# A change to a kernel

A Trainium2 kernel in raw Bass. Each change is traced through the code before it is run; then its result is given, and at the end why.

## The inputs

The reference program's inputs, by name, type and shape:

~~~text
x: float32 [2, 512, 512]
ctx_768: float32 [2, 8192, 384]
L0_xattn_Wq: float32 [512, 512]
L0_xattn_bq: float32 [512]
L0_xattn_Wk: float32 [384, 512]
L0_xattn_bk: float32 [512]
L0_xattn_Wv: float32 [384, 512]
L0_xattn_bv: float32 [512]
L0_xattn_W1: float32 [512, 1024]
L0_xattn_b1: float32 [1024]
L0_xattn_W2: float32 [1024, 512]
L0_xattn_b2: float32 [512]
L0_attn_ln1_g: float32 [512]
L0_attn_ln1_b: float32 [512]
L0_attn_ln2_g: float32 [512]
L0_attn_ln2_b: float32 [512]
L0_attn_rms_w: float32 [512]
L0_attn_in_proj_w: float32 [512, 1024]
L0_attn_conv_w: float32 [512, 4]
L0_attn_conv_b: float32 [512]
L0_attn_x_proj_w: float32 [512, 96]
L0_attn_dt_proj_w: float32 [64, 512]
L0_attn_dt_proj_b: float32 [512]
L0_attn_A_log: float32 [512, 16]
L0_attn_D_param: float32 [512]
L0_attn_out_proj_w: float32 [512, 512]
L0_attn_ffn_w1: float32 [512, 2048]
L0_attn_ffn_b1: float32 [2048]
L0_attn_ffn_w2: float32 [2048, 512]
L0_attn_ffn_b2: float32 [512]
L0_ffn_W_fc: float32 [2048, 512]
L0_ffn_b_fc: float32 [2048]
L0_ffn_A_fc: float32 [16, 512]
L0_ffn_B_fc: float32 [2048, 16]
L0_ffn_W_proj: float32 [512, 2048]
L0_ffn_b_proj: float32 [512]
L0_ffn_A_proj: float32 [16, 2048]
L0_ffn_B_proj: float32 [512, 16]
~~~

## The kernel

This version passes the check below. Parts that the changes do not touch are left out, as marked.

~~~python
from contextlib import ExitStack
import numpy as np
import concourse.bass as bass
from concourse import mybir
P = 128
F32 = mybir.dt.float32
F32R = mybir.dt.float32r
ALU = mybir.AluOpType
ACT = mybir.ActivationFunctionType
AX = mybir.AxisListType
NB = 2
NTOK = 512
NT = NTOK // P
D = 512
KD = D // P
# ... lines 16 to 21 left out
NG = NH // HG
# ... lines 23 to 29 left out
F1 = 2 * D
F2 = 4 * D
NS = 16
RK = 64
TAPS = 4
# ... lines 35 to 113 left out
    _seen[side_bank(_x)] = _x
FREED = {x: sum(y[0] == x[0] for y in list(SIDE_POS)[:n + 1]) for x, n in SIDE_POS.items()}
S_STEP = 2
S_SLOTS = 4
S_PER = NS // S_STEP
# ... lines 119 to 129 stand in the diff
MIX_0 = S_ALL + 2
LN2_0 = MIX_0 + 1
TURN_2 = LN2_0 + NT
# ... lines 133 to 154 stand in the diff
     + stage(1, "ffn2") + stage(0, "fc") + stage(0, "lora2") + stage(0, "proj")[:3] + stage(1, "ln3_T")
     + stage(0, "proj")[3:] + stage(1, "lora1") + stage(1, "fc") + stage(1, "lora2") + stage(1, "proj"))]
UNIT_BANK, UNIT_NTH, READY_AT = {}, {}, {}
_used, _signalled = [0] * 8, [0] * 8
for _banks, _units in SEGMENTS:
    for _n, _x in enumerate(_units):
        _k = _banks[_n % len(_banks)]
        UNIT_BANK[_x], UNIT_NTH[_x] = _k, _used[_k]
        _used[_k] += 1
        if _x[1] != "ssm":
            _signalled[_k] += 1
            READY_AT[_x] = _signalled[_k]
K = 1024
def emit(nc, t_in, out):
    with ExitStack() as ctx:
        def sem(name):
            return ctx.enter_context(nc.semaphore(name))
        def sb(name, shape, dt=F32, c=ctx):
            return c.enter_context(nc.sbuf_tensor(name, shape, dt))
        q_rows = nc.dram_tensor("q_rows", (2, P, KD, NTOK), F32, kind="Internal").ap()
        o_rows = nc.dram_tensor("o_rows", (NB, P, NH * NT, HE), F32, kind="Internal").ap()
        bc_rows = nc.dram_tensor("bc_rows", (NB, 2, NS * NTOK), F32, kind="Internal").ap()
# ... lines 177 to 192 left out
        s_var = [sem(f"s_var{b}") for b in range(NB)]
        s_std = [sem(f"s_std{b}") for b in range(NB)]
        s_ready = [sem(f"s_ready{i}") for i in range(8)]
        s_free = [sem(f"s_free{i}") for i in range(8)]
        s_norm = [sem(f"s_norm{b}") for b in range(NB)]
# ... lines 198 to 202 left out
        s_oload = [sem(f"s_oload{b}") for b in range(NB)]
# ... lines 204 to 222 left out
        s_xr = [sem(f"s_xr{b}") for b in range(NB)]
        s_sb = sem("s_sb")
        s_exp = sem("s_exp")
        s_pv = sem("s_pv")
        s_sum = sem("s_sum")
        s_den = sem("s_den")
        s_w = {n: sem(f"s_w_{n}") for n in ("bv", "w1", "w2", "m1b", "in", "outp", "m2s", "m3b", "row", "lora")}
# ... lines 230 to 235 stand in the diff
        s_bcst = sem("s_bcst")
        s_bc = [sem(f"s_bc{i}") for i in range(2)]
        s_abs = sem("s_abs")
        s_ln = sem("s_ln")
        s_delta = sem("s_delta")
# ... lines 241 to 248 left out
        ps = ctx.enter_context(nc.psum_tensor("ps", [P, 8, 512], F32))
        ident = sb("ident", [P, P])
        ones = sb("ones", [P, HD])
        cols = sb("cols", [P, 96])
        stats = [sb(f"stats{b}", [P, NT, 6]) for b in range(NB)]
        mv = [sb(f"mv{b}", [P, NT, 2]) for b in range(NB)]
        std = [sb(f"std{b}", [P, NT]) for b in range(NB)]
        msq = [sb(f"msq{b}", [P, NT]) for b in range(NB)]
        negA = sb("negA", [P, KD, NS])
# ... lines 258 to 261 left out
        for n, k in (("bq", KD), ("bk", KD), ("b1", F1 // P), ("conv_w", KD * TAPS), ("conv_b", KD),
# ... lines 263 to 265 left out
        def col(n, i=0):
            return cols[:, COL[n][0] + i:COL[n][0] + i + 1]
        def bank(w):
            return ps[:, UNIT_BANK[w], :]
# ... lines 270 to 272 left out
        qs = sb("qs", [P, NH, NTOK], F32R, att)
# ... lines 274 to 284 left out
        xqT = sb("xqT", [P, KD, NTOK], c=qscope)
        QH = sb("QH", [P, KD, NTOK], F32R, qscope)
        QL = sb("QL", [P, KD, NTOK], F32R, qscope)
        qscope.close()
        pf = sb("pf", [P, P_SLOTS, HG * NTOK], c=att)
        psum = sb("psum", [P, 2, HG * NTOK], c=att)
        ot = sb("ot", [P, NTOK], c=att)
        dt_ = sb("dt_", [P, NTOK], c=att)
# ... lines 293 to 301 left out
        def place(name, at, shape, dt=F32):
            with ExitStack() as c:
                if at:
                    sb("below_" + name, [P, at], mybir.dt.uint8, c)
                return sb(name, shape, dt, c)
        def pair(name, at, shape, dt=F32):
            return [place(f"{name}{b}", at + 8 * K * b, shape, dt) for b in range(NB)]
        x_res = pair("x_res", 0, [P, NT, D])
        tn = pair("tn", 16 * K, [P, NT, D])
        dx = pair("dx", 16 * K, [P, KD, NTOK])
        tTl = pair("tTl", 16 * K, [P, KD, NTOK], F32R)
        tT = pair("tT", 32 * K, [P, KD, NTOK])
        hr = pair("hr", 32 * K, [P, NT, D])
        delta = pair("delta", 32 * K, [P, KD, NTOK])
        tTh = pair("tTh", 32 * K, [P, KD, NTOK], F32R)
        xa = pair("xa", 48 * K, [P, NT, D])
        lBf_s = place("lBf_s", 48 * K, [LRS, F2], F32R)
# ... lines 319 to 325 stand in the diff
        BC = place("BC", 128 * K, [P, 2, 2, S_STEP, NTOK])
        w_in = place("w_in", 144 * K, [P, KD, 2 * D])
        w_x = place("w_x", 160 * K, [P, KD, RK + 2 * NS])
        rden = place("rden", 162 * K - 512, [P, NH * NT])
        w_dt = place("w_dt", 162 * K, [RK, D])
        dbc = place("dbc", 164 * K, [RK + 2 * NS, NTOK])
# ... lines 332 to 337 stand in the diff
        m3b = place("m3b", 200 * K, [P, 2, D])
        row = place("row", 204 * K, [P, D])
        wA = place("wA", 96 * K, [P, KD * F2])
        qA = place("qA", 96 * K, [P, KD * F2], F32R)
        wB = [place("wB0", 80 * K, [P, KD * F2 // 2]), place("wB1", 128 * K, [P, KD * F2 // 2])]
        qB = [place("qB0", 80 * K, [P, KD * F2 // 2], F32R), place("qB1", 128 * K, [P, KD * F2 // 2], F32R)]
        lBf = place("lBf", 128 * K, [LRS, F2])
        lBp = place("lBp", 136 * K, [LRS, D])
        lAf = place("lAf", 138 * K, [P, KD, LR])
        lAp = place("lAp", 139 * K, [P, F2 // P, LR])
        hidH = place("hidH", 144 * K, [P, F2 // P, NTOK], F32R)
        hidLs = [place("hidL_a", 64 * K, [P, F2 // P // 2, NTOK], F32R),
                 place("hidL_b", 176 * K, [P, F2 // P // 2, NTOK], F32R)]
        lAp_s = place("lAp_s", 192 * K, [P, F2 // P, 3, 2, LR], F32R)
        lBp_s = place("lBp_s", 198 * K, [LRS, D], F32R)
        ranks = place("ranks", 200 * K, [LRS, NTOK], F32R)
        lAf_s = place("lAf_s", 202 * K, [P, KD, 3, 2, LR], F32R)
# ... lines 355 to 361 left out
        def barrier(eng, n):
            eng.drain().then_inc(s_bar, 1)
            eng.wait_ge(s_bar, 5 * (n + 1))
        def unit_ready(eng, w):
            eng.wait_ge(s_ready[UNIT_BANK[w]], READY_AT[w])
        def unit_free(eng, w):
# ... lines 368 to 373 stand in the diff
            b, p = divmod(n, PER_BATCH)
            if p < PIECES_1:
                unit_ready(eng, (b, "ffn1", PIECE * p + PIECE - 1))
            elif p < PER_BATCH - 1:
                eng.wait_ge(s_piece, b * (PIECES_1 - 1) + p - PIECES_1 + 1)
            else:
                unit_ready(eng, (b, "ffn2", NT - 1))
# ... lines 381 to 386 left out
        def side_freed(eng, x):
            eng.wait_ge({"K": s_kfree, "V": s_vfree}[x[0]], FREED[x])
        def keys_stacked(eng, g):
            eng.wait_ge(s_ks[g % NG], (g // NG + 1) * (48 * HG))
        @block.sync
        def _(sp):
            sp.dma_start(cols[:, 0:COL["eps"][0]], t_in["cols"]).then_inc(s_small, 16)
            sp.dma_start(negA[:], t_in["A_log"].rearrange("(k p) n -> p k n", p=P)).then_inc(s_small, 16)
            def load_x(b):
                sp.dma_start(xin[:], t_in["x"][b:b + 1].rearrange("b (t p) d -> p (b t) d", p=P)
                             ).then_inc(s_x, 16)
            def load_context(c, i):
                half = slice(i * CH // 2, (i + 1) * CH // 2)
                b, at = divmod(c * CH + i * (CH // 2), SEQ)
                sp.dma_start(cT[:, :, half], t_in["ctxT"][b:b + 1, :, at:at + CH // 2]
                             .rearrange("b (k p) m -> p (b k) m", p=P)).then_inc(s_ctx[i], 16)
            load_x(0)
            for name, dst in (("Wk", Wk[:]), ("Wv", Wv[:])):
                sp.dma_start(dst, t_in[name].rearrange("(k p) n -> p k n", p=P)).then_inc(s_wkv, 16)
                if name == "Wk":
                    for i in range(2):
                        load_context(0, i)
                    sp.dma_start(Wq[:], t_in["Wq"].rearrange("(k p) n -> p k n", p=P)).then_inc(s_wq, 16)
            sp.wait_ge(s_norm[0], NT)
            load_x(1)
            for g in range(NG):
                unit_emptied(sp, (0, "q", g))
# ... lines 414 to 447 left out
            for g in range(NG):
                unit_emptied(sp, (1, "q", g))
# ... lines 450 to 452 left out
            for g in range(NGT):
                more = g % NG == 1 and g // NG + 1 < NB * NCH
# ... lines 455 to 472 left out
            def load_out(b):
                sp.dma_start(oin[b][:], o_rows[b]).then_inc(s_oload[b], 16)
            def load_residual(b):
                sp.dma_start(x_res[b][:], t_in["x"][b:b + 1].rearrange("b (t p) d -> p (b t) d", p=P)
# ... lines 477 to 483 stand in the diff
            sp.dma_start(m1b[:, 0:4, :], t_in["m1b"][:, 0:4, :]).then_inc(s_w["m1b"], 16)
            sp.dma_start(w_in[:], t_in["in_proj"].rearrange("(k p) n -> p k n", p=P)).then_inc(s_w["in"], 16)
            sp.dma_start(w_x[:], t_in["x_proj"].rearrange("(k p) n -> p k n", p=P)).then_inc(s_w["m2s"], 16)
            sp.dma_start(w_dt[:], t_in["dt_proj"]).then_inc(s_w["m2s"], 16)
            load_residual(1)
            sp.dma_start(m3b[:], t_in["m3b"][:, 0:2, :]).then_inc(s_w["m3b"], 16)
            sp.dma_start(row[:].unsqueeze(1), t_in["m3b"][:, 2:3, :]).then_inc(s_w["row"], 16)
            def store_bc(b):
                unit_emptied(sp, (b, "dbc", 0))
                sp.dma_start(bc_rows[b].rearrange("a (s n) -> (a s) n", s=NS), dbc[RK:RK + 2 * NS, :]
                             ).then_inc(s_bcst, 16)
                sp.wait_ge(s_bcst, b * 16 + 16)
            def load_bc(b, q):
                n, size = b * S_PER + q, S_STEP * NTOK
# ... lines 498 to 503 left out
            def load_piece(n):
# ... lines 505 to 507 left out
                if p < PIECES_1:
                    src = t_in["ffn_w1"][:, p * PIECE * P:(p + 1) * PIECE * P]
                else:
                    src = t_in["ffn_w2"][(p - PIECES_1) * PIECE * P:(p - PIECES_1 + 1) * PIECE * P, :]
# ... lines 512 to 516 left out
            unit_ready(sp, (1, "xw2", NT - 1))
            sp.dma_start(w_out[:], t_in["out_proj"].rearrange("(k p) n -> p k n", p=P)).then_inc(s_w["outp"], 16)
# ... lines 519 to 521 left out
            unit_ready(sp, (1, "dt", KD - 1))
# ... lines 523 to 540 left out
            for name, dst in (("A_fcT", lAf), ("A_projT", lAp)):
                sp.dma_start(dst[:], t_in[name].rearrange("(k p) n -> p k n", p=P)).then_inc(s_w["lora"], 16)
            for name, dst in (("B_fcT", lBf), ("B_projT", lBp)):
                sp.dma_start(dst[:], t_in[name]).then_inc(s_w["lora"], 16)
# ... lines 545 to 553 left out
            sp.dma_start(row[:].unsqueeze(1), t_in["m3b"][:, 3:4, :]).then_inc(s_w["row"], 16)
            for b in range(NB):
                for t in range(NT):
                    sp.wait_ge(s_fin_out, b * NT + t + 1)
                    sp.dma_start(out[b, t * P:(t + 1) * P, :], x_res[b][:, t, :]).then_inc(s_out, 16)
            sp.wait_ge(s_out, NB * NT * 16)
        @block.gpsimd
        def _(pool):
            pool.memset(ident[:], 0.0).then_inc(s_ident, 1)
# ... lines 563 to 582 left out
            for run in range(RUNS):
# ... lines 584 to 588 left out
                for n in range(ADDS):
# ... lines 590 to 592 left out
                    pool.tensor_tensor(acc, before, pf[:, tile % P_SLOTS, :], ALU.add).then_inc(s_sum, 1)
# ... lines 594 to 600 left out
        def _(dve):
            dve.memset(cols[:, COL["eps"][0]:COL["eps"][0] + 1], EPS).then_inc(s_eps, 1)
            for i in range(8):
                dve.memset(stats[0][:, 0, 0:1], 0.0).then_inc(s_free[i], 1)
                dve.wait_ge(s_free[i], 1)
# ... lines 606 to 608 left out
            def link(ins):
                links[0] += 1
                ins.then_inc(s_vch, 1)
                dve.wait_ge(s_vch, links[0])
            def empties(ins, w):
                ins.then_inc(s_free[UNIT_BANK[w]], 1)
                unit_emptied(dve, w)
            roots = [0] * NB
            def spread_of(b, t, src, rms=False):
# ... lines 618 to 621 left out
                if rms:
                    link(dve.tensor_tensor(var, mean, mean, ALU.mult))
                    dve.tensor_tensor(var, variance, var, ALU.add).then_inc(s_var[b], 1)
                else:
                    dve.tensor_scalar(var, variance, 0.0, None, ALU.add).then_inc(s_var[b], 1)
# ... lines 627 to 646 left out
            def turned(b, stage, dst):
                for t in range(NT):
                    unit_ready(dve, (b, stage, t))
                    w = (b, stage, t)
                    empties(dve.tensor_copy(dst[:, :, t * P:(t + 1) * P],
                                            bank(w).rearrange("p (k n) -> p k n", k=KD)), w)
# ... lines 653 to 664 left out
            def queries(b):
                for g in range(KD):
# ... lines 667 to 673 left out
                    dve.scalar_tensor_tensor(QL[:, g, :], bank(w), col("bq", g), QH[:, g, :].bitcast(F32),
                                             ALU.add, ALU.subtract).then_inc(s_free[UNIT_BANK[w]], 1)
# ... lines 676 to 684 left out
            def empty(x):
# ... lines 686 to 699 left out
                else:
# ... lines 701 to 709 left out
                    dve.tensor_tensor(o, o, parts, ALU.add).then_inc(s_wfree, 1)
# ... lines 711 to 727 left out
            for nth, (x, pieces) in enumerate(LEAD_IN):
                if nth == 2:
                    queries(0)
                    unit_emptied(dve, (0, "q", KD - 1))
                if nth == 6:
                    turned(1, "ln_q_T", xqT)
# ... lines 734 to 745 left out
            def attended(b):
                dve.wait_ge(s_oload[b], 16)
                link(dve.reciprocal(rden[:].unsqueeze(2), oin[b][:, :, HD:HE]))
                if b == 0:
                    dve.wait_ge(s_w["bv"], 16)
                for t in range(NT):
                    o = oin[b][:].rearrange("p (h t) e -> p h t e", t=NT)[:, :, t, 0:HD]
                    r = rden[:].rearrange("p (h t) -> p h t", t=NT)[:, :, t:t + 1]
                    link(dve.tensor_tensor(tn[b][:, t, :].rearrange("p (h d) -> p h d", h=NH), o,
                                           r.broadcast_to([P, NH, HD]), ALU.mult))
                    dve.tensor_tensor(tn[b][:, t, :], tn[b][:, t, :], m1b[:, 4, :], ALU.add).then_inc(s_norm[b], 1)
            var_of = {}
            def half_norm(b, h):
                k, second = divmod(h, 2)
                if not second:
                    if k < NT:
# ... lines 762 to 768 stand in the diff
                        var_of[b, k - 1, "hr"] = spread_of(b, k - 1, hr[b], rms=True)
                else:
                    if k < NT:
                        normalise(b, k, var_of[b, k, "x"], x_res[b], xa[b])
                        var_of[b, k, "xa"] = spread_of(b, k, xa[b])
# ... lines 774 to 780 stand in the diff
                empties(dve.tensor_copy(xip[:, f, TAPS:TAPS + NTOK], bank(w)), w)
                link(dve.tensor_scalar(xc[b][:, f, :], xip[:, f, 1:1 + NTOK], col("conv_w", f * TAPS),
                                       col("conv_b", f), ALU.mult, ALU.add))
                for j in range(1, TAPS):
                    last = dve.scalar_tensor_tensor(xc[b][:, f, :], xip[:, f, 1 + j:1 + j + NTOK],
                                                    col("conv_w", f * TAPS + j), xc[b][:, f, :],
                                                    ALU.mult, ALU.add)
                    if j < TAPS - 1:
                        link(last)
                last.then_inc(s_conv, 1)
# ... lines 791 to 806 stand in the diff
                w = (b, "ssm", e)
                dve.wait_ge(s_ysum, b * S_ALL + S_ALL - KD + (e + 1))
                if e == 0:
                    unit_emptied(dve, (b, "xz", 2 * KD - 1))
                empties(dve.scalar_tensor_tensor(xc[b][:, e, :], xc[b][:, e, :], col("Dp", e), bank(w),
                                                 ALU.mult, ALU.add), w)
                dve.tensor_tensor(zs[b][:, e, :], zs[b][:, e, :], xc[b][:, e, :], ALU.mult).then_inc(s_y, 1)
            def mixed(b, t):
                if t < NT:
                    w = (b, "mix_out", t)
                    unit_ready(dve, w)
                    empties(dve.tensor_tensor(xa[b][:, t, :], xa[b][:, t, :], bank(w), ALU.add), w)
                    var_of[b, t, "mix"] = spread_of(b, t, xa[b])
                if t > 0:
                    if t == 1 and b == 0:
                        dve.wait_ge(s_w["m3b"], 16)
                    normalise(b, t - 1, var_of[b, t - 1, "mix"], xa[b], tn[b], m3b[:, 0, :], m3b[:, 1, :],
                              signal=s_norm[b])
            def inputs(j):
# ... lines 826 to 833 left out
                    dve.wait_ge(s_ysum, j - S_SLOTS + 1)
                dve.tensor_tensor(bx[:, j % S_SLOTS, :, :], BC[:, n % 2, 0, :, :],
                                  dx[b][:, e, :].unsqueeze(1).broadcast_to([P, S_STEP, NTOK]),
                                  ALU.mult).then_inc(s_bx, 1)
# ... lines 838 to 868 stand in the diff
                conv(0, f)
            take_dbc(0)
            for e in range(KD):
                step_sizes(0, e)
            inputs(0)
            for j in range(PAIRS):
# ... lines 875 to 878 left out
                for s in range(S_STEP):
                    last = dve.tensor_tensor_scan(bx[:, slot, s, :], dA[:, slot, s, :], bx[:, slot, s, :], 0.0,
                                                  ALU.mult, ALU.add)
# ... lines 882 to 888 left out
            def stack_lora(src, dst):
                for r in (0, 2):
                    g = slice(r * LR2, (r + 1) * LR2)
                    link(dve.tensor_copy(dst[g, :], src[g, :]))
                g = slice(LR2, 2 * LR2)
                link(dve.tensor_copy(dst[g, :], src[g, :]))
                link(dve.tensor_tensor(dst[g, :], src[g, :], dst[g, :].bitcast(F32), ALU.subtract))
            def split_lora(src, dst):
                hi, lo = dst[:, :, 0, 0, :], dst[:, :, 0, 1, :]
                link(dve.tensor_copy(hi, src[:]))
                link(dve.tensor_tensor(lo, src[:], hi.bitcast(F32), ALU.subtract))
                for r in (1, 2):
                    link(dve.tensor_copy(dst[:, :, r, :, :], dst[:, :, 0, :, :].bitcast(F32)))
            def largest(i, srcs):
# ... lines 903 to 908 left out
                link(last)
# ... lines 910 to 933 left out
            def fed(b):
                for t in range(NT):
                    w = (b, "ffn2", t)
                    unit_ready(dve, w)
                    if t == 0 and b == 0:
                        dve.wait_ge(s_w["row"], 16)
# ... lines 940 to 967 left out
            def finished(b, t):
                w = (b, "proj", t)
                unit_ready(dve, w)
                ins = dve.scalar_tensor_tensor(x_res[b][:, t, :], bank(w), qstat[:, 1, 2:3], x_res[b][:, t, :],
                                               ALU.mult, ALU.add)
                ins.then_inc(s_free[UNIT_BANK[w]], 1)
                unit_emptied(dve, w)
                dve.tensor_tensor(x_res[b][:, t, :], x_res[b][:, t, :], row[:], ALU.add).then_inc(s_fin_out, 1)
# ... lines 976 to 984 left out
            dve.wait_ge(s_w["lora"], 64)
# ... lines 986 to 1000 left out
            dve.wait_ge(s_w["row"], 32)
# ... lines 1002 to 1012 left out
        def _(act):
# ... lines 1014 to 1028 left out
            def shrink(of):
# ... lines 1030 to 1032 left out
                act.activation(al[:], dm[:], ACT.Exp, scale=SCALE).then_inc(s_alpha, 1)
            def take_side(x):
                act.wait_ge(s_side, side_count(x))
                src = ps[:, side_bank(x), :]
                if x[0] == "K":
                    if x[1] > 0:
                        keys_stacked(act, x[1] - 1)
                    act.activation(KH[:, x[2] * 512:(x[2] + 1) * 512], src, ACT.Identity,
                                   bias=col("bk", x[1] % NG)).then_inc(s_kvh, 1)
                else:
                    v = V[:, x[1] % NG, x[2] * 16:(x[2] + 1) * 16, :]
                    act.copy(v.rearrange("p m d -> p (m d)"), src).then_inc(s_vfree, 1)
            def probabilities(u):
# ... lines 1046 to 1051 left out
                act.activation(pf[:, tile % P_SLOTS, j * NTOK:(j + 1) * NTOK], ps[:, S_BANK + u % S_BANKS, :],
                               ACT.Exp, scale=SCALE).then_inc(s_exp, 1)
            def take_out(of):
                act.wait_ge(s_pv, MT * (of + 1))
                act.copy(ot[:], ps[:, O_BANK, :]).then_inc(s_ot, 1)
            def take_sums(of):
                act.wait_ge(s_den, MT // NSUM * (of + 1))
                act.copy(dt_[:], ps[:, DEN_BANK, :]).then_inc(s_dt, 1)
# ... lines 1060 to 1066 left out
            for i in range(STEPS):
# ... lines 1068 to 1071 left out
                if i % UPG == 1 and 1 <= i // UPG <= NGT:
                    take_out(i // UPG - 1)
                if i % UPG == BURST * HG + 1 and 1 <= i // UPG <= NGT:
                    take_sums(i // UPG - 1)
                for x in work_at(i):
# ... lines 1077 to 1087 stand in the diff
                    root(b, k)
                if k > 0 and not second:
                    root(b, k - 1)
            def gated(b, f):
# ... lines 1092 to 1098 stand in the diff
                for e in range(KD):
                    w = (b, "dt", e)
                    unit_ready(act, w)
                    act.activation(dx[b][:, e, :], bank(w), ACT.Abs, bias=col("dt_b", e)).then_inc(s_abs, 1)
                for e in range(KD):
                    act.wait_ge(s_abs, b * (2 * KD) + (e + 1))
                    act.activation(dx[b][:, e, :], dx[b][:, e, :], ACT.Exp, scale=-1.0).then_inc(s_abs, 1)
            def logs(b):
                for e in range(KD):
                    act.wait_ge(s_abs, b * (2 * KD) + KD + (e + 1))
                    act.activation(dx[b][:, e, :], dx[b][:, e, :], ACT.Ln, bias=1.0).then_inc(s_ln, 1)
            def fed(b, f):
                w = (b, "ffn1", f)
                unit_ready(act, w)
                act.activation(hid(f), bank(w), ACT.Relu, bias=col("ffn_b1", f)).then_inc(s_free[UNIT_BANK[w]], 1)
            def gelu(b, f):
                w = (b, "fc", f)
                unit_ready(act, w)
                act.activation(hid(f), bank(w), ACT.Gelu, bias=col("b_fc", f), scale=qstat[:, 0, 2:3]
                               ).then_inc(s_free[UNIT_BANK[w]], 1)
# ... lines 1119 to 1143 stand in the diff
            for j in range(PAIRS):
                b, i = divmod(j, S_ALL)
                q, e = divmod(i, KD)
                if q == 0:
                    act.wait_ge(s_delta, b * KD + (e + 1))
                if j >= S_SLOTS:
                    act.wait_ge(s_scan, j - S_SLOTS + 1)
                for s in range(S_STEP):
                    n = S_STEP * q + s
# ... lines 1153 to 1158 stand in the diff
                beside(j)
            for t in range(NT):
                root(1, t)
            for f in range(F2 // P):
                fed(1, f)
# ... lines 1164 to 1172 left out
        def _(pe):
            pe.wait_ge(s_ident, 2)
            pe.wait_ge(s_small, 32)
            def turn(b, stage, src, base):
                for t in range(NT):
                    w = (b, stage, t)
                    pe.wait_ge(s_norm[b], base + t + 1)
                    unit_free(pe, w)
                    for f in range(KD):
                        last = pe.transpose(bank(w)[:, f * P:(f + 1) * P], src[:, t, f * P:(f + 1) * P],
                                            ident[:])
                    last.then_inc(s_ready[UNIT_BANK[w]], 1)
            def turned(b, stage):
                unit_emptied(pe, (b, stage, NT - 1))
            def product(w, pairs):
                unit_free(pe, w)
                for i, (lhsT, rhs) in enumerate(pairs):
                    m = lhsT.free_size()
                    last = pe.matmul(bank(w)[0:m, 0:rhs.free_size()], lhsT, rhs, start=(i == 0),
                                     stop=(i == len(pairs) - 1))
                last.then_inc(s_ready[UNIT_BANK[w]], 1)
            def fill_side(x, pieces):
                dst = ps[:, side_bank(x), :]
# ... lines 1196 to 1218 left out
            def fill(x):
                pe.wait_ge(s_wfree, work_count(x))
                dst = work_bank(x)
# ... lines 1222 to 1264 left out
            def sums(run):
# ... lines 1266 to 1269 left out
                for j in range(HG):
                    last = pe.matmul(ps[j * HD:(j + 1) * HD, DEN_BANK, :], ones[:],
                                     psum[:, run % 2, j * NTOK:(j + 1) * NTOK], start=(r == 0),
# ... lines 1273 to 1281 left out
            def queries(b):
                turn(b, "ln_q_T", xq, 0)
                turned(b, "ln_q_T")
                pe.wait_ge(s_wq, 16)
                for g in range(KD):
                    product((b, "q", g), [(Wq[:, f, g * P:(g + 1) * P], xqT[:, f, :]) for f in range(KD)])
# ... lines 1288 to 1298 left out
            for g in range(KD):
                unit_emptied(pe, (1, "q", g))
# ... lines 1301 to 1303 left out
            for i in range(STEPS):
# ... lines 1305 to 1309 left out
                for x in work_at(i):
                    if x[0] != "A":
                        fill(x)
                if i > 0 and i % (BURST * HG) == 0 and i // (BURST * HG) - 1 <= BURSTS:
                    burst(i // (BURST * HG) - 1)
# ... lines 1315 to 1326 stand in the diff
                        pe.wait_ge(s_w["w2"], 16)
                    unit_emptied(pe, (b, "xw1", F1 // P - 1))
                product((b, "xw2", t), [(xhid[:, f, t * P:(t + 1) * P], xw2[:, f, :]) for f in range(F1 // P)])
            def xz(b, m):
                if m == 0:
                    turned(b, "rms_T")
# ... lines 1333 to 1342 stand in the diff
                for e in range(KD):
                    product((b, "dt", e), [(w_dt[:, e * P:(e + 1) * P], dbc[0:RK, :])])
            def mix(b, t):
                if t == 0:
                    pe.wait_ge(s_y, b * KD + KD)
                    if b == 0:
                        pe.wait_ge(s_w["outp"], 16)
                product((b, "mix_out", t), [(zs[b][:, f, t * P:(t + 1) * P], w_out[:, f, :]) for f in range(KD)])
            def up(b, m):
                if m == 0:
                    turned(b, "ln2_T")
# ... lines 1354 to 1357 left out
                product((b, "ffn1", m), [(w[:, f, m % PIECE * P:(m % PIECE + 1) * P], tT[b][:, f, :])
                                         for f in range(KD)])
            def down(b, k):
# ... lines 1361 to 1363 left out
                unit_emptied(pe, (b, "ffn1", k))
                w = ring[n % RING][:].rearrange("p (k n) -> p k n", k=PIECE)
                for t in range(NT):
                    x = (b, "ffn2", t)
                    if k == 0:
                        unit_free(pe, x)
                    last = pe.matmul(bank(x), hid(k)[:, t * P:(t + 1) * P], w[:, k % PIECE, :], start=(k == 0),
                                     stop=(k == F2 // P - 1))
                    if k == F2 // P - 1:
                        last.then_inc(s_ready[UNIT_BANK[x]], 1)
                if k % PIECE == PIECE - 1 and k < F2 // P - 1:
                    last.then_inc(s_piece, 1)
            def y_sum(j):
                b, i = divmod(j, S_ALL)
                q, e = divmod(i, KD)
                w = (b, "ssm", e)
# ... lines 1380 to 1382 left out
                for s in range(S_STEP):
                    last = pe.matmul(bank(w), ident[:], bx[:, j % S_SLOTS, s, :], start=(q == 0 and s == 0),
                                     stop=(q == S_PER - 1 and s == S_STEP - 1))
                last.then_inc(s_ysum, 1)
            def lora_down(b, stage, a, pairs):
                w = (b, stage, 0)
                unit_free(pe, w)
                for f in range(len(pairs)):
                    if stage == "lora2":
                        pe.wait_ge(s_hsplit, b * (F2 // P) + f + 1)
                    for i, x in enumerate(pairs[f]):
                        last = pe.matmul(bank(w)[0:LRS, :], a[:, f, :, :, :].rearrange("p r a l -> p (r a l)"), x,
                                         start=(f == 0 and i == 0), stop=(f == len(pairs) - 1 and i == 1))
                last.then_inc(s_ready[UNIT_BANK[w]], 1)
            def with_lora(x, pairs, lora, before):
                unit_free(pe, x)
                for i, (lhsT, rhs) in enumerate(pairs):
                    pe.matmul(bank(x), lhsT, rhs, start=(i == 0), stop=False)
                unit_emptied(pe, before)
                pe.matmul(bank(x), lora[0], lora[1], start=False, stop=True).then_inc(s_ready[UNIT_BANK[x]], 1)
            qAv = qA[:].rearrange("p (k n) -> p k n", k=KD)
            def wide(b):
                pe.wait_ge(s_quant, 1)
                for m in range(F2 // P):
                    with_lora((b, "fc", m), [(qAv[:, f, m * P:(m + 1) * P], x[b][:, f, :])
                                             for f in range(KD) for x in (tTh, tTl)],
                              (lBf_s[:, m * P:(m + 1) * P], ranks[:]), (b, "lora1", 0))
# ... lines 1410 to 1413 left out
                with_lora((b, "proj", t), [(x[:, t * P:(t + 1) * P], proj_weights(f))
                                           for f in range(F2 // P) for x in (hidH[:, f, :], hidL(f))],
                          (ranks[:, t * P:(t + 1) * P], lBp_s[:]), (b, "lora2", 0))
            def first_lora(b):
# ... lines 1418 to 1429 stand in the diff
                    dt_of(1)
                if MIX_0 <= j < MIX_0 + NT:
                    mix(0, j - MIX_0)
                if j == TURN_2:
                    turn(0, "ln2_T", tn[0], 3 * NT)
                if FFN1_0 <= j < FFN1_0 + F2 // P:
                    up(0, j - FFN1_0)
# ... lines 1437 to 1454 stand in the diff
            for k in range(PAIRS - FFN2_0, MIX_AT):
                down(0, k)
            for t in range(NT):
                mix(1, t)
            for k in range(MIX_AT, F2 // P):
                down(0, k)
            turn(1, "ln2_T", tn[1], 3 * NT)
            for m in range(8):
                up(1, m)
            turn(0, "ln3_T", xa[0], 4 * NT)
# ... lines 1465 to 1473 left out
            turn(1, "ln3_T", xa[1], 4 * NT)
# ... lines 1475 to 1479 left out
def kernel(**inputs):
# ... lines 1481 to 1490 left out
    conv_w = arr("L0_attn_conv_w").reshape(KD, P, TAPS).transpose(1, 0, 2).reshape(P, KD * TAPS)
    data = {
# ... lines 1493 to 1495 left out
        "W1": arr("L0_xattn_W1"), "W2": arr("L0_xattn_W2"),
        "cols": _np.concatenate([columns(arr("L0_xattn_bq")), columns(arr("L0_xattn_bk")),
                                 columns(arr("L0_xattn_b1")), conv_w, columns(arr("L0_attn_conv_b")),
# ... lines 1499 to 1512 left out
    arrays, t_in = {}, {}
    for name, a in data.items():
        a = _np.ascontiguousarray(a)
        arrays[f"in_{name}"] = a
        t_in[name] = nc.dram_tensor(f"in_{name}", a.shape, _mybir.dt.from_np(a.dtype), kind="ExternalInput").ap()
# ... lines 1518 to 1521 left out
~~~

## The check

Each version is built for the chip and then run in the instruction-level simulator with its race detector on. The run must end, and the outputs must be finite and agree with the reference within bounds. A version can fail by a data race, a semaphore race, a deadlock, NaN or inf, wrong values, a read of memory that it has not written, or a refusal by the build. The simulator fills memory that was never written with NaN and refuses most reads of bytes that still belong to an earlier tile.

## Change 1, to the kernel above

~~~diff
--- before.py
+++ after.py
@@ -119,11 +119,14 @@
 S_ALL = KD * S_PER
 PAIRS = NB * S_ALL
 EXP_LEAD = 3
-NORM_1 = 2
+XW2_1 = 0
+NORM_1 = 3
+DIAG_1 = 8
 TURN_1 = NORM_1 + 2 * (NT + 1) - 1
 XZ_1 = TURN_1 + 2
-CONV_1 = XZ_1 + 1
-DBC_1 = XZ_1 + 2 * KD
+CONV_1 = XZ_1 + KD
+Z_1 = (CONV_1 + KD, CONV_1 + KD + 2, CONV_1 + KD + 2, CONV_1 + KD + 3)
+DBC_1 = CONV_1 + KD + 1
 DT_1 = DBC_1 + 2
 DELTA_1 = DT_1 + 4
 GATE_0 = S_ALL - 2
@@ -133,22 +136,25 @@
 FFN1_0 = TURN_2 + 2
 FFN2_0 = FFN1_0 + F2 // P
 MIX_AT = PAIRS - FFN2_0 + 2
+AHEAD_1 = 5
 RING = 4
 PIECE = 4
 PIECES_1 = F2 // P // PIECE
 PER_BATCH = 2 * PIECES_1
 def stage(b, name):
     n = {"ln_q_T": NT, "q": KD, "att_T": NT, "xw1": F1 // P, "xw2": NT, "rms_T": NT, "xz": 2 * KD, "dbc": 1,
-         "dt": KD, "ssm": KD, "mix_out": NT, "ln2_T": NT, "ffn1": F2 // P, "ffn2": NT, "ln3_T": NT, "lora1": 1,
+         "dt": KD, "conv": KD, "ssm": KD, "mix_out": NT, "ln2_T": NT, "ffn1": F2 // P, "ffn2": NT, "ln3_T": NT, "lora1": 1,
          "fc": F2 // P, "lora2": 1, "proj": NT}[name]
     return [(b, name, i) for i in range(n)]
 ALL_BANKS = tuple(range(8))
 LOW, HIGH = ALL_BANKS[:4], ALL_BANKS[4:]
 SEGMENTS = [
     ((2, 3, 4, 5), stage(0, "ln_q_T") + stage(0, "q") + stage(1, "ln_q_T") + stage(1, "q")),
-    (ALL_BANKS, stage(0, "att_T") + stage(0, "xw1") + stage(1, "att_T") + stage(0, "xw2") + stage(1, "xw1")
-     + stage(0, "rms_T") + stage(0, "xz") + stage(0, "dbc") + stage(0, "dt")),
-    (LOW, stage(1, "xw2") + stage(1, "rms_T") + stage(1, "xz") + stage(1, "dbc") + stage(1, "dt")
+    (ALL_BANKS, stage(0, "att_T") + stage(0, "xw1") + stage(1, "att_T") + stage(0, "xw2")
+     + stage(1, "xw1")[:AHEAD_1] + stage(0, "rms_T") + stage(0, "xz")[:6] + stage(0, "dbc") + stage(0, "xz")[6:7]
+     + stage(0, "dt") + stage(0, "xz")[7:] + stage(1, "xw1")[AHEAD_1:]),
+    (LOW, stage(1, "xw2") + stage(1, "rms_T") + stage(1, "xz")[:KD] + stage(1, "conv") + stage(1, "xz")[KD:KD + 1]
+     + stage(1, "dbc") + stage(1, "xz")[KD + 1:] + stage(1, "dt")
      + stage(0, "mix_out") + stage(0, "ln2_T") + stage(0, "ffn1") + stage(0, "ffn2")),
     (HIGH, stage(0, "ssm") + stage(1, "ssm") + stage(1, "mix_out") + stage(1, "ln2_T")),
     (HIGH + LOW, stage(1, "ffn1")[:8] + stage(0, "ln3_T") + stage(1, "ffn1")[8:] + stage(0, "lora1")
@@ -230,6 +236,8 @@
         s_ring = [sem(f"s_ring{i}") for i in range(RING)]
         s_piece = sem("s_piece")
         s_lsplit = sem("s_lsplit")
+        s_diag = sem("s_diag")
+        s_hr = sem("s_hr")
         s_row = sem("s_row")
         s_xc = sem("s_xc")
         s_conv = sem("s_conv")
@@ -319,7 +327,7 @@
         xc = [place("xc0", 64 * K, [P, KD, NTOK]), place("xc1", 80 * K, [P, KD, NTOK])]
         zs = [place("zs0", 72 * K, [P, KD, NTOK]), place("zs1", 88 * K, [P, KD, NTOK])]
         xhid = place("xhid", 80 * K, [P, F1 // P, NTOK])
-        xw1 = place("xw1", 96 * K, [P, KD, F1])
+        xw1 = place("xw1", 96 * K, [P, 2, KD, F1 // 2])
         dA = place("dA", 96 * K, [P, S_SLOTS, S_STEP, NTOK])
         oin = [place(f"oin{b}", 112 * K + b * (8 * K + 256), [P, NH * NT, HE]) for b in range(NB)]
         bx = place("bx", 112 * K, [P, S_SLOTS, S_STEP, NTOK])
@@ -332,6 +340,7 @@
         m1b = place("m1b", 166 * K, [P, 5, D])
         xip = place("xip", 176 * K - 256, [P, KD, NTOK + TAPS])
         xw2 = place("xw2", 184 * K, [P, F1 // P, D])
+        diag = place("diag", 184 * K, [P, KD * TAPS, P])
         ring = [place(f"ring{i}", (144 + 8 * i) * K, [P, 4 * 512]) for i in range(RING)]
         hids = [place("hid_a", 64 * K, [P, F2 // P // 2, NTOK]), place("hid_b", 176 * K, [P, F2 // P // 2, NTOK])]
         w_out = place("w_out", 192 * K, [P, KD, D])
@@ -368,6 +377,11 @@
             eng.wait_ge(s_free[UNIT_BANK[w]], UNIT_NTH[w] + 1)
         def unit_emptied(eng, w):
             eng.wait_ge(s_free[UNIT_BANK[w]], UNIT_NTH[w] + 2)
+        def convolved(eng, b):
+            if b == 0:
+                eng.wait_ge(s_xc, KD)
+            else:
+                unit_emptied(eng, (b, "conv", KD - 1))
         def piece_loaded(eng, n):
             eng.wait_ge(s_ring[n % RING], 16 * (n // RING + 1))
         def piece_used(eng, n):
@@ -477,7 +491,9 @@
                              ).then_inc(s_xr[b], 16)
             load_out(0)
             sp.dma_start(m1b[:, 4:5, :], t_in["m1b"][:, 4:5, :]).then_inc(s_w["bv"], 16)
-            sp.dma_start(xw1[:], t_in["W1"].rearrange("(k p) n -> p k n", p=P)).then_inc(s_w["w1"], 16)
+            for i in range(2):
+                sp.dma_start(xw1[:, i, :, :], t_in["W1"][:, i * F1 // 2:(i + 1) * F1 // 2]
+                             .rearrange("(k p) n -> p k n", p=P)).then_inc(s_w["w1"], 16)
             load_out(1)
             sp.dma_start(xw2[:], t_in["W2"].rearrange("(k p) n -> p k n", p=P)).then_inc(s_w["w2"], 16)
             load_residual(0)
@@ -762,7 +778,6 @@
                         w = (b, "xw2", k)
                         unit_ready(dve, w)
                         empties(dve.tensor_tensor(x_res[b][:, k, :], x_res[b][:, k, :], bank(w), ALU.add), w)
-                        link(dve.tensor_tensor(x_res[b][:, k, :], x_res[b][:, k, :], m1b[:, 0, :], ALU.add))
                         var_of[b, k, "x"] = spread_of(b, k, x_res[b])
                     if k > 0:
                         normalise(b, k - 1, var_of[b, k - 1, "xa"], xa[b], hr[b], m1b[:, 1, :], m1b[:, 2, :])
@@ -774,7 +789,16 @@
                     if k > 0:
                         normalise(b, k - 1, var_of[b, k - 1, "hr"], hr[b], tn[b], m1b[:, 3, :], rms=True,
                                   signal=s_norm[b])
-                        link(dve.tensor_tensor(xa[b][:, k - 1, :], xa[b][:, k - 1, :], hr[b][:, k - 1, :], ALU.add))
+            def with_bias(b):
+                dve.wait_ge(s_xr[b], 16)
+                for t in range(NT):
+                    last = dve.tensor_tensor(x_res[b][:, t, :], x_res[b][:, t, :], m1b[:, 0, :], ALU.add)
+                link(last)
+            def add_norm(b):
+                for t in range(NT):
+                    last = dve.tensor_tensor(xa[b][:, t, :], xa[b][:, t, :], hr[b][:, t, :], ALU.add)
+                last.then_inc(s_hr, 1)
+                dve.wait_ge(s_hr, b + 1)
             def conv(b, f):
                 w = (b, "xz", f)
                 unit_ready(dve, w)
@@ -791,16 +815,16 @@
             def take_dbc(b):
                 w = (b, "dbc", 0)
                 unit_ready(dve, w)
-                if b > 0:
-                    dve.wait_ge(s_bcst, b * 16)
                 empties(dve.tensor_copy(dbc[:], bank(w)[0:RK + 2 * NS, :]), w)
             def step_sizes(b, e):
                 w = (b, "dt", e)
+                if e == 0:
+                    unit_ready(dve, (b, "xz", 2 * KD - 1))
                 dve.wait_ge(s_ln, b * KD + (e + 1))
                 empties(dve.tensor_scalar(delta[b][:, e, :], bank(w), col("dt_b", e), 0.0, ALU.add, ALU.max), w)
                 link(dve.tensor_tensor(delta[b][:, e, :], delta[b][:, e, :], dx[b][:, e, :], ALU.add))
                 if e == 0:
-                    dve.wait_ge(s_xc, b * KD + KD)
+                    convolved(dve, b)
                 dve.tensor_tensor(dx[b][:, e, :], delta[b][:, e, :], xc[b][:, e, :], ALU.mult
                                   ).then_inc(s_delta, 1)
             def gate(b, e):
@@ -838,31 +862,26 @@
             def beside(j):
                 if NORM_1 <= j < NORM_1 + 2 * (NT + 1):
                     half_norm(1, j - NORM_1)
-                if j == TURN_1 + 1:
-                    turned(1, "rms_T", tT[1])
-                if CONV_1 <= j < CONV_1 + KD:
-                    conv(1, j - CONV_1)
-                if j == DBC_1 + 1:
-                    take_dbc(1)
+                if j == TURN_1:
+                    add_norm(1)
                 if DELTA_1 <= j < DELTA_1 + KD:
                     step_sizes(1, j - DELTA_1)
                 if GATE_0 <= j < GATE_0 + KD:
                     gate(0, j - GATE_0)
                 if LN2_0 <= j <= LN2_0 + NT:
                     mixed(0, j - LN2_0)
-                if j == TURN_2 + 1:
-                    turned(0, "ln2_T", tT[0])
                 if GATE_0 + S_ALL <= j:
                     gate(1, j - GATE_0 - S_ALL)
             attended(0)
             turned(0, "att_T", tT[0])
             attended(1)
             turned(1, "att_T", tT[1])
-            dve.wait_ge(s_xr[0], 16)
-            dve.wait_ge(s_xr[1], 16)
             dve.wait_ge(s_w["m1b"], 16)
+            with_bias(0)
+            with_bias(1)
             for h in range(2 * (NT + 1)):
                 half_norm(0, h)
+            add_norm(0)
             turned(0, "rms_T", tT[0])
             link(dve.memset(xip[:, :, 0:TAPS], 0.0))
             for f in range(KD):
@@ -1077,11 +1096,37 @@
                     if x[0] == "M":
                         shrink(x[1])
             barrier(act, 0)
-            def hidden(b):
-                for f in range(F1 // P):
+            def hidden(b, fs):
+                for f in fs:
                     w = (b, "xw1", f)
                     unit_ready(act, w)
                     act.activation(xhid[:, f, :], bank(w), ACT.Relu, bias=col("b1", f)).then_inc(s_free[UNIT_BANK[w]], 1)
+            def turned(b, stage, dst):
+                for t in range(NT):
+                    w = (b, stage, t)
+                    unit_ready(act, w)
+                    act.copy(dst[:, :, t * P:(t + 1) * P], bank(w).rearrange("p (k n) -> p k n", k=KD)
+                             ).then_inc(s_free[UNIT_BANK[w]], 1)
+            def diagonals(f):
+                if f == 0:
+                    unit_ready(act, (1, "xw2", NT - 1))
+                for j in range(f * TAPS, (f + 1) * TAPS):
+                    last = act.activation(diag[:, j, :], ident[:], ACT.Identity, scale=col("conv_w", j))
+                last.then_inc(s_diag, 1)
+            def inner(f):
+                w = (1, "xz", f)
+                unit_ready(act, w)
+                act.copy(xip[:, f, TAPS:TAPS + NTOK], bank(w)).then_inc(s_free[UNIT_BANK[w]], 1)
+            def take_conv(f):
+                w = (1, "conv", f)
+                unit_ready(act, w)
+                act.activation(xc[1][:, f, :], bank(w), ACT.Silu, bias=col("conv_b", f)
+                               ).then_inc(s_free[UNIT_BANK[w]], 1)
+            def take_dbc(b):
+                w = (b, "dbc", 0)
+                unit_ready(act, w)
+                act.wait_ge(s_bcst, b * 16)
+                act.copy(dbc[:], bank(w)[0:RK + 2 * NS, :]).then_inc(s_free[UNIT_BANK[w]], 1)
             def half_roots(b, h):
                 k, second = divmod(h, 2)
                 if k < NT:
@@ -1092,7 +1137,7 @@
                 w = (b, "xz", KD + f)
                 unit_ready(act, w)
                 act.activation(zs[b][:, f, :], bank(w), ACT.Silu).then_inc(s_free[UNIT_BANK[w]], 1)
-            def convolved(b, f):
+            def smoothed(b, f):
                 act.wait_ge(s_conv, b * KD + (f + 1))
                 act.activation(xc[b][:, f, :], xc[b][:, f, :], ACT.Silu).then_inc(s_xc, 1)
             def decays(b):
@@ -1119,25 +1164,37 @@
             def beside(j):
                 if NORM_1 <= j < NORM_1 + 2 * (NT + 1):
                     half_roots(1, j - NORM_1)
+                if DIAG_1 <= j < DIAG_1 + KD:
+                    diagonals(j - DIAG_1)
+                if j == TURN_1 + 1:
+                    act.wait_ge(s_hr, NB)
+                    turned(1, "rms_T", tT[1])
+                if XZ_1 + 1 <= j < XZ_1 + 1 + KD:
+                    inner(j - XZ_1 - 1)
                 if CONV_1 + 1 <= j < CONV_1 + 1 + KD:
-                    convolved(1, j - CONV_1 - 1)
-                if XZ_1 + KD + 1 <= j < XZ_1 + KD + 1 + KD:
-                    gated(1, j - XZ_1 - KD - 1)
+                    take_conv(j - CONV_1 - 1)
+                for f in range(KD):
+                    if j == Z_1[f] + 1:
+                        gated(1, f)
+                if j == DBC_1 + 1:
+                    take_dbc(1)
                 if j == DT_1 + 1:
                     decays(1)
                 if j == DT_1 + 2:
                     logs(1)
+                if j == TURN_2 + 1:
+                    turned(0, "ln2_T", tT[0])
                 if LN2_0 <= j < LN2_0 + NT:
                     root(0, j - LN2_0)
                 if FFN1_0 + 1 <= j < FFN1_0 + 1 + F2 // P:
                     fed(0, j - FFN1_0 - 1)
-            hidden(0)
+            hidden(0, range(F1 // P))
             for h in range(2 * (NT + 1)):
                 half_roots(0, h)
-            hidden(1)
+            hidden(1, range(AHEAD_1))
             for f in range(KD):
-                convolved(0, f)
-            for f in range(KD):
+                smoothed(0, f)
+            for f in range(KD - 1):
                 gated(0, f)
             decays(0)
             logs(0)
@@ -1153,6 +1210,9 @@
                     last = act.activation(dA[:, j % S_SLOTS, s, :], delta[b][:, e, :], ACT.Exp,
                                           scale=negA[:, e, n:n + 1])
                 last.then_inc(s_dA, 1)
+                if j == 1:
+                    hidden(1, range(AHEAD_1, F1 // P))
+                    gated(0, KD - 1)
                 if j >= EXP_LEAD:
                     beside(j - EXP_LEAD)
             for j in range(PAIRS - EXP_LEAD, PAIRS):
@@ -1315,12 +1375,14 @@
                 if side_at(i):
                     fill_side(*side_at(i))
             barrier(pe, 0)
-            def first_product(b):
-                turned(b, "att_T")
-                if b == 0:
-                    pe.wait_ge(s_w["w1"], 16)
-                for m in range(F1 // P):
-                    product((b, "xw1", m), [(xw1[:, f, m * P:(m + 1) * P], tT[b][:, f, :]) for f in range(KD)])
+            def first_product(b, ms):
+                if 0 in ms:
+                    turned(b, "att_T")
+                    if b == 0:
+                        pe.wait_ge(s_w["w1"], 32)
+                for m in ms:
+                    w = xw1[:, m // 4, :, m % 4 * P:(m % 4 + 1) * P]
+                    product((b, "xw1", m), [(w[:, f, :], tT[b][:, f, :]) for f in range(KD)])
             def second_product(b, t):
                 if t == 0:
                     if b == 0:
@@ -1333,10 +1395,16 @@
                     if b == 0:
                         pe.wait_ge(s_w["in"], 16)
                 product((b, "xz", m), [(w_in[:, f, m * P:(m + 1) * P], tT[b][:, f, :]) for f in range(KD)])
+            def conv(f):
+                if f == 0:
+                    pe.wait_ge(s_diag, KD)
+                unit_emptied(pe, (1, "xz", f))
+                product((1, "conv", f), [(diag[:, f * TAPS + j, :], xip[:, f, 1 + j:1 + j + NTOK])
+                                         for j in range(TAPS)])
             def dbc_of(b):
                 if b == 0:
                     pe.wait_ge(s_w["m2s"], 32)
-                pe.wait_ge(s_xc, b * KD + KD)
+                convolved(pe, b)
                 product((b, "dbc", 0), [(w_x[:, f, :], xc[b][:, f, :]) for f in range(KD)])
             def dt_of(b):
                 unit_emptied(pe, (b, "dbc", 0))
@@ -1418,12 +1486,17 @@
                 turned(b, "ln3_T")
                 lora_down(b, "lora1", lAf_s, [(tTh[b][:, f, :], tTl[b][:, f, :]) for f in range(KD)])
             def beside(j):
-                if j < 2:
-                    second_product(1, 2 + j)
+                if XW2_1 <= j < XW2_1 + 2 * NT and (j - XW2_1) % 2 == 0:
+                    second_product(1, (j - XW2_1) // 2)
                 if j == TURN_1:
                     turn(1, "rms_T", tn[1], 2 * NT)
-                if XZ_1 <= j < XZ_1 + 2 * KD:
+                if XZ_1 <= j < XZ_1 + KD:
                     xz(1, j - XZ_1)
+                if CONV_1 <= j < CONV_1 + KD:
+                    conv(j - CONV_1)
+                for f in range(KD):
+                    if j == Z_1[f]:
+                        xz(1, KD + f)
                 if j == DBC_1:
                     dbc_of(1)
                 if j == DT_1:
@@ -1437,18 +1510,19 @@
                 if FFN2_0 <= j:
                     down(0, j - FFN2_0)
             turn(0, "att_T", tn[0], NT)
-            first_product(0)
+            first_product(0, range(F1 // P))
             turn(1, "att_T", tn[1], NT)
             for t in range(NT):
                 second_product(0, t)
-            first_product(1)
+            first_product(1, range(AHEAD_1))
             turn(0, "rms_T", tn[0], 2 * NT)
-            for m in range(2 * KD):
+            for m in range(6):
                 xz(0, m)
             dbc_of(0)
+            xz(0, 6)
             dt_of(0)
-            for t in range(2):
-                second_product(1, t)
+            xz(0, 7)
+            first_product(1, range(AHEAD_1, F1 // P))
             for j in range(PAIRS):
                 y_sum(j)
                 beside(j)
~~~

### Trace

1. Diff hunks.
- Constants: XW2_1=0, NORM_1=3, DIAG_1=8, so TURN_1=12, XZ_1=14, CONV_1=18, Z_1=(22,24,24,25), DBC_1=23, DT_1=25, DELTA_1=29.
- `stage` and SEGMENTS: unit "conv", AHEAD_1=5, new order over banks 0-7 and 0-3.
- Semaphores s_diag, s_hr.
- xw1 becomes [P,2,KD,512] with two DMAs; the wait becomes 32. diag is placed at 184K.
- Helper `convolved(eng, b)`.
- DVE: with_bias, add_norm, take_dbc without s_bcst, xz wait in step_sizes; `beside` loses turned, conv, take_dbc.
- ACT: split hidden, turned, diagonals, inner, take_conv, take_dbc, smoothed; work at j == 1.
- PE: split first_product, conv(f), spread second_product(1), new order.

2. Does PE issue order match SEGMENTS? Banks by index mod 8: att_T0 0-3, xw1_0 4-11, att_T1 12-15, xw2_0 16-19, xw1_1[0..4] 20-24, rms_T0 25-28, xz0..5 29-34, dbc 35, xz6 36, dt 37-40, xz7 41, xw1_1[5..7] 42-44. PE issues exactly that. Previous owners: xz7 (bank 1) follows xz4, freed by gated(0,0); xw1_1[5] (bank 2) follows xz5; [6] (bank 3) follows dbc; [7] (bank 4) follows xz6, freed by gated(0,2). All those frees precede the ACT loop or come from DVE take_dbc. No cycle.

3. Can ACT start? Order: hidden(0), roots, hidden(1, 0..4), smoothed(0), gated 0..2, decays, logs, j=0, j=1, then hidden(1, 5..7) and gated(0,3). j=1 needs s_delta 2, from DVE step_sizes(0,1). step_sizes(0,0) waits for xz7 ready, which PE issues needing only gated(0,0). y_sum(0) on bank 4 must wait for xw1_1[7], freed by ACT at j=1, which needs nothing from y_sum. second_product(1,1) on bank 1 waits for gated(0,3), also j=1. It starts.

4. dA and xw1 share bytes: dA is 4 slots × 4 KiB at 96K, xw1 16 KiB at 96K. Does dA(0) or dA(1) destroy weights still needed by xw1_1[5..7]? Slots 0 and 1 are 96K-104K, which is `xw1[:, 0]`, columns of m=0..3. ACT took xw1_1[0..4] in `hidden(1, range(AHEAD_1))` first, so those reads are over. Slots 2 and 3 cover 104K-112K, m=4..7; they are written at j=2,3, after hidden(1, range(5, 8)) waited on all three products. The split layout closes this. The two loads raise s_w["w1"] to 32, the wait is 32, and each half has src and dst [P,4,512].

5. tT[0] and delta[0] share 32K. xz7 now runs after dt, so delta could overwrite its moving operand. `unit_ready(dve, (b, "xz", 2 * KD - 1))` in step_sizes, e == 0, orders it. For b=1, PE at j=25 runs xz(1,7) before dt_of(1), and the same wait applies. The late xw1_1 products read tT[1] at 40K, first overwritten by hr[1] in half_norm(1,2) after xw2 readiness, which is later on PE.

6. s_hr: add_norm(0) leaves 1, add_norm(1) leaves 2. hr[1] lies under tT[1], now written by ACT. DVE at j=12 runs half_norm(1,9), then add_norm(1); ACT at beside(13), iteration 16, does `act.wait_ge(s_hr, NB)` before turned. Only the last of four adds increments; the Trainium skill's TensorE and VectorE pages call the DVE queue strict FIFO with a pipeline drain per op, so the last completion covers the earlier ones. add_norm(0) waits 1 before DVE turned(0, "rms_T") overwrites hr[0]. with_bias waits s_xr and the 'm1b' load and links its last add; the sum x + b2 + product is unchanged.

7. diag: 16×128×4 = 8 KiB, 184K-192K, over the first half of xw2. diagonals(0) waits `unit_ready(act, (1, "xw2", NT - 1))`, PE j=6. w_out starts at 192K, so it is disjoint. xip ends at 188224 bytes, below 188416. hid_b (176K-192K) is written by fed after conv products have been taken. ident was written before barrier 0, as were the cols. Operands: ident SBUF input, [P,1] scale pointer, fp32 output: legal. PE waits s_diag 4, four increments.

8. xip: inner(f) overwrites batch 0's rows. ACT itself waited s_conv in smoothed(0, f), signalled by the last DVE tap read. Padding columns 0:4 were zeroed before conv(0) and inner writes from 4. PE conv(f) waits `unit_emptied(pe, (1, "xz", f))`. Taps read 1+j..513+j, same as the DVE version, with weight f*TAPS+j; diag is diagonal, so transposition is harmless. The bias enters in Silu. xc[1] overlays xhid (80K), whose last readers, xw2(1,3), were waited for by ACT.

9. LOW segment: xw2 0-3, rms 0-3, xz0-3, conv 0-3, xz4 bank 0, dbc 1, xz5 bank 2, xz6 bank 3, xz7 bank 0, dt 1,2,3,0. PE: j=14-17 xz, 18-21 conv, 22 xz4, 23 dbc, 24 xz5 and xz6, 25 xz7 then dt. It matches.

10. Deadlock test in that window. PE at j=23 waits conv3 emptied: ACT iteration 25, needing s_scan 22; PE has already posted 24 y_sums. PE at j=25 waits dbc emptied (iteration 27, s_scan 24), then xz5 and xz6 (iteration 28), then xz7 (iteration 29, s_scan 26). DVE needs s_ysum j-3 for inputs(j); with 26 posted it reaches past scan 25. DVE step_sizes(1,0) at j=29 needs logs at ACT iteration 30, s_scan 27, already passed. ACT iteration 32+e needs s_delta from DVE at j=29+e. inputs(32+e) at DVE loop 31+e, if it leads by one, also has its dx. No cycle.

11. take_dbc(1) on ACT: `act.wait_ge(s_bcst, b * 16)` protects batch 0's store; PE's dt reads of dbc ended before decays(0). xc[1] reaches DVE through convolved(dve, 1) and PE through convolved(pe, 1). s_xc stops at 4 and printed waits ask only 4. gated(1,3) is last on ACT, so gate(1,0)'s wait covers all zs[1].

12. turned(0,"ln2_T") on ACT at beside(40), iteration 43: tT[0] overlays delta[0], last read by ACT at iteration 31. PE turn at j=39 needs DVE mixed at 39; PE up at 41 waits for ACT iteration 43, needing s_scan 40. It runs.

13. The sync queue waits unit_ready for (1, xw2, 3), now at PE j=6 instead of j=1. If the BC load for q=1 (needed by inputs(4)) stood behind it, a hang would follow. Those lines are left out; BC has two buffers, and no printed line shows the bad order. The ring load waits for dt(1,3), after xz7's last w_in read and the conv reads.

14. Weighing: no printed fault. The riskiest access is dA over xw1, closed by the half-split layout and `hidden(1, range(AHEAD_1, F1 // P))` at j == 1. The residual doubt is the unseen sync ordering of the BC loads. The forecast is a pass.

Verdict before the run: it passes the check (chance of passing: 84 in 100).

### Result

The version passed the check. It also gave the right result on a Trainium2 chip.

## Why change 1 passed

A near version deadlocked:

~~~text
DeadlockException: Deadlock detected!
simulate(): machine quiescent with 37 timeline(s) still parked — deadlock:
  core 0 I-1318: parked on SemWait { wait: SyncWait { sync_type: semaphore, id: 136, ant_name: Some("s_free1"), wait_mode: sem_ge_imm, wait_value: Some(12), wait_reg: None }, receive_overhead_ns: 0 }
  core 0 I-16735: parked on SemWait { wait: SyncWait { sync_type: semaphore, id: 127, ant_name: Some("s_ready0"), wait_mode: sem_ge_imm, wait_value: Some(11), wait_reg: None }, receive_overhead_ns: 8 }
[cut]
~~~

From that version to this one:

~~~diff
--- before.py
+++ after.py
@@ -378,4 +378,9 @@
         def unit_emptied(eng, w):
             eng.wait_ge(s_free[UNIT_BANK[w]], UNIT_NTH[w] + 2)
+        def convolved(eng, b):
+            if b == 0:
+                eng.wait_ge(s_xc, KD)
+            else:
+                unit_emptied(eng, (b, "conv", KD - 1))
         def piece_loaded(eng, n):
             eng.wait_ge(s_ring[n % RING], 16 * (n // RING + 1))
@@ -820,5 +825,5 @@
                 link(dve.tensor_tensor(delta[b][:, e, :], delta[b][:, e, :], dx[b][:, e, :], ALU.add))
                 if e == 0:
-                    dve.wait_ge(s_xc, b * KD + KD)
+                    convolved(dve, b)
                 dve.tensor_tensor(dx[b][:, e, :], delta[b][:, e, :], xc[b][:, e, :], ALU.mult
                                   ).then_inc(s_delta, 1)
@@ -1116,5 +1121,6 @@
                 w = (1, "conv", f)
                 unit_ready(act, w)
-                act.activation(xc[1][:, f, :], bank(w), ACT.Silu, bias=col("conv_b", f)).then_inc(s_xc, 1)
+                act.activation(xc[1][:, f, :], bank(w), ACT.Silu, bias=col("conv_b", f)
+                               ).then_inc(s_free[UNIT_BANK[w]], 1)
             def take_dbc(b):
                 w = (b, "dbc", 0)
@@ -1132,5 +1138,5 @@
                 unit_ready(act, w)
                 act.activation(zs[b][:, f, :], bank(w), ACT.Silu).then_inc(s_free[UNIT_BANK[w]], 1)
-            def convolved(b, f):
+            def smoothed(b, f):
                 act.wait_ge(s_conv, b * KD + (f + 1))
                 act.activation(xc[b][:, f, :], xc[b][:, f, :], ACT.Silu).then_inc(s_xc, 1)
@@ -1188,5 +1194,5 @@
             hidden(1, range(AHEAD_1))
             for f in range(KD):
-                convolved(0, f)
+                smoothed(0, f)
             for f in range(KD - 1):
                 gated(0, f)
@@ -1399,5 +1405,5 @@
                 if b == 0:
                     pe.wait_ge(s_w["m2s"], 32)
-                pe.wait_ge(s_xc, b * KD + KD)
+                convolved(pe, b)
                 product((b, "dbc", 0), [(w_x[:, f, :], xc[b][:, f, :]) for f in range(KD)])
             def dt_of(b):
~~~

Each unit on a PSUM bank must raise that bank's `s_free` once, because `unit_free` waits `UNIT_NTH[w] + 1`. That rule comes from the code. The change adds four "conv" units to banks 0 to 3, and `take_conv` keeps the count with `.then_inc(s_free[UNIT_BANK[w]], 1)`.

In the near version `take_conv` raised `s_xc` instead. Bank 0 carries six units before the LOW list, then xw2, rms_T, xz0, conv0 and xz4. So xz4 is number 10 and PE needs `s_free0` at 11, but without conv0's increment it stops at 10. PE is therefore likely parked there; that line is cut from the message.

The two printed waits fit. `s_ready0` at 11 is the readiness of xz4, so I-16735 is likely `gated(1, 0)` on ACT. `s_free1` at 12 fits `unit_emptied` of (1, "dbc", 0), number 10 on bank 1, so I-1318 is likely the sync queue in `store_bc(1)`. The first unit of dt would also wait for 12, but PE does not get that far.

With the increment moved, `s_xc` ends at 4, so the batch 1 readers of xc need `convolved(eng, b)`, which waits for the last conv bank to be emptied.

The trace in hindsight. The forecast was right. Steps 9 and 10 decided it: the LOW order was matched to PE's issue order, and ACT's emptying of conv3 was placed at iteration 25, with `s_scan` at 22 against 24 posted y_sums. Step 11 closed the other half, `s_xc` stopping at 4. The trace never quoted the `s_free` increment in `take_conv`, on which these counts rest. Step 13 rested on left-out lines; the pass settles its doubt that a BC load stands fatally behind the wait for (1, "xw2", 3), which moved from j=1 to j=6.

To carry over. When a change adds a unit to a counted rotation of PSUM banks, check that its consumer raises that bank's free semaphore exactly once. If the increment moves from another semaphore, check that every waiter on the old one that counts that increment is moved too.
